# A change to a kernel

A Trainium2 kernel in raw Bass. Each change is traced through the code before it is run; then its result is given, and at the end why.

## The inputs

From the reference program:

~~~python
kernel_name = 'mk_conv_seq_d1_conv_nchw512_04e874'
_drawn_inputs = setup_inputs
def setup_inputs(seed: int = 0):
    np.random.seed(seed)
    _w = jnp.asarray
    def _rec_inputs():
        import jax
        import jax.numpy as jnp
        _gk = jax.random.key(seed)
        x = 7.22e-05 + 1 * jax.random.normal(jax.random.fold_in(_gk, 1), (16, 512, 32, 32), jnp.float32)
        return x
    x = _rec_inputs()
    def _L0_conv_setup():
        import jax, jax.numpy as jnp
        import numpy as np
        NUM_GROUPS = 32
        EPS = 1e-06
        def group_norm(x, gamma, beta):
            B, C, H, W = x.shape
            xg = x.reshape(B, NUM_GROUPS, C // NUM_GROUPS, H, W)
            mean = xg.mean(axis=(2, 3, 4), keepdims=True)
            var = xg.var(axis=(2, 3, 4), keepdims=True)
            xn = ((xg - mean) * jax.lax.rsqrt(var + EPS)).reshape(B, C, H, W)
            return xn * gamma[None, :, None, None] + beta[None, :, None, None]
        def conv1x1(x, w, b):
            return jnp.einsum('bchw,oc->bohw', x, w) + b[None, :, None, None]
        key = jax.random.key(seed)
        B, C, H, W = (16, 512, 32, 32)
        ks = jax.random.split(key, 12)
        s = 1.0 / np.sqrt(C)
        return {'x': jax.random.normal(ks[0], (B, C, H, W), dtype=jnp.float32), 'gn_gamma': jnp.ones((C,), dtype=jnp.float32), 'gn_beta': jnp.zeros((C,), dtype=jnp.float32), 'wq': jax.random.normal(ks[1], (C, C), dtype=jnp.float32) * s, 'bq': jnp.zeros((C,), dtype=jnp.float32), 'wk': jax.random.normal(ks[2], (C, C), dtype=jnp.float32) * s, 'bk': jnp.zeros((C,), dtype=jnp.float32), 'wv': jax.random.normal(ks[3], (C, C), dtype=jnp.float32) * s, 'bv': jnp.zeros((C,), dtype=jnp.float32), 'wp': jax.random.normal(ks[4], (C, C), dtype=jnp.float32) * s, 'bp': jnp.zeros((C,), dtype=jnp.float32)}
    _L0_conv_all = _L0_conv_setup()
    _L0_conv_in = {k: v for k, v in _L0_conv_all.items() if k in ('gn_gamma', 'gn_beta', 'wq', 'bq', 'wk', 'bk', 'wv', 'bv', 'wp', 'bp', )}
    del _L0_conv_all
    return {
        "x": x,
        "L0_conv_gn_gamma": _L0_conv_in["gn_gamma"],
        "L0_conv_gn_beta": _L0_conv_in["gn_beta"],
        "L0_conv_wq": _L0_conv_in["wq"],
        "L0_conv_bq": _L0_conv_in["bq"],
        "L0_conv_wk": _L0_conv_in["wk"],
        "L0_conv_bk": _L0_conv_in["bk"],
        "L0_conv_wv": _L0_conv_in["wv"],
        "L0_conv_bv": _L0_conv_in["bv"],
        "L0_conv_wp": _L0_conv_in["wp"],
        "L0_conv_bp": _L0_conv_in["bp"],
    }
def setup_inputs(seed=0):
    import zlib
    import numpy as np
    out = dict(_drawn_inputs(seed))
    spreads = {'L0_conv_gn_gamma': (1.0, 0.551),
     'L0_conv_gn_beta': (0.0, 0.1),
     'L0_conv_bq': (0.0, 0.8),
     'L0_conv_bk': (0.0, 0.8),
     'L0_conv_bv': (0.0, 0.1),
     'L0_conv_bp': (0.0, 0.1)}
    factors = {}
    for name, (base, spread) in spreads.items():
        noise = np.random.default_rng([zlib.crc32(name.encode()), seed]).standard_normal(out[name].shape)
        drawn = base * np.exp(spread * noise) if base else spread * noise
        out[name] = jnp.asarray(drawn.astype(out[name].dtype))
    for name, factor in factors.items():
        out[name] = (out[name] * factor).astype(out[name].dtype)
    return out
~~~

## The kernel

This version passes the check below. Parts that the changes do not touch are left out, as marked.

~~~python
from contextlib import ExitStack
import numpy as np
import concourse.bass as bass
from concourse import mybir
F32 = mybir.dt.float32
F32R = mybir.dt.float32r
ALU = mybir.AluOpType
# ... lines 8 to 14 stand in the diff
    NT = N // P
    HN = N // 2
    TH = NT // 2
    GROUP = C // 32
    EPS = 1e-6
    SCALE = float(C) ** -0.5
# ... lines 21 to 46 stand in the diff
    with ctx:
        def sb(name, shape, dt=F32):
            return ctx.enter_context(nc.sbuf_tensor(name, shape, dt))
        def sem(name):
            return ctx.enter_context(nc.semaphore(name))
        x_in = sb("x_in", [P, 2, N])
        xn_hi = [sb(f"xn_hi{p}", [P, KC, N], F32R) for p in range(2)]
# ... lines 54 to 70 stand in the diff
        u_bias = sb("u_bias", [P, KC])
        k_row = sb("k_row", [P, KC])
        o_bias = sb("o_bias", [P, KC])
# ... lines 74 to 77 left out
        t_bias = sb("t_bias", [P, 2, NT])
# ... lines 79 to 92 left out
        neg_shift = sb("neg_shift", [P, 2])
        row_sum = sb("row_sum", [P, 2])
        row_inv = sb("row_inv", [P, 2])
        with ExitStack() as early:
            w_q, w_k, w_v, w_pt = [early.enter_context(nc.sbuf_tensor(n, [P, KC, C], F32))
                                   for n in ("w_q", "w_k", "w_v", "w_pt")]
            x_0 = early.enter_context(nc.sbuf_tensor("x_0", [P, KC, N], F32))
            bias_dot = early.enter_context(nc.sbuf_tensor("bias_dot", [P, 3, C], F32))
        v_hi = sb("v_hi", [P, NT, C], F32R)
        v_lo = sb("v_lo", [P, NT, C], F32R)
# ... lines 103 to 122 stand in the diff
        s_uhi = sem("s_uhi")
        s_vhi = sem("s_vhi")
        s_exp = sem("s_exp")
        s_pthi = sem("s_pthi")
        s_free = sem("s_free")
        s_bias = sem("s_bias")
        s_bn = sem("s_bn")
        s_mv = sem("s_mv")
        s_mom1_hi = sem("s_mom1_hi")
        s_mom1 = sem("s_mom1")
# ... lines 133 to 136 left out
        s_mom2 = sem("s_mom2")
# ... lines 138 to 145 left out
        s_colout = sem("s_colout")
        s_max = sem("s_max")
# ... lines 148 to 153 stand in the diff
            return ap[bass.ds(b, 1), chunk * P:(chunk + 1) * P, n0:n0 + n].rearrange("a p i -> p (a i)")
        @block.sync
        def _(sp):
            def load_pair(b, pair):
                for j in range(2):
# ... lines 159 to 198 stand in the diff
            def step(instruction):
                instruction.then_inc(s_const, 1)
                done[0] += 1
# ... lines 202 to 213 stand in the diff
            pool.wait_ge(s_const, made)
            made = step(nc.gpsimd.affine_select(out=blocks, in_=blocks, compare_op=ALU.is_ge, fill=0.0, base=GROUP - 1,
                                                pattern=[[GROUP, P // GROUP], [0, GROUP]], channel_multiplier=-1))
# ... lines 217 to 219 left out
            for m in range(1 - NQ, NQ):
                made = step(nc.gpsimd.affine_select(out=diagonals, in_=diagonals, compare_op=ALU.not_equal, fill=1.0,
                                                    base=Q * m, pattern=[[-1, P]], channel_multiplier=1))
# ... lines 223 to 225 left out
            def root(s, n, at):
                pool.wait_ge(s_free, at + 1)
# ... lines 228 to 239 left out
        def _(pe):
            def product(acc, left_hi, left_lo, right_hi, right_lo, n, inc):
                for k in range(n):
                    nc.tensor.matmul(acc, left_hi(k), right_hi(k), start=(k == 0), stop=False)
                    nc.tensor.matmul(acc, left_hi(k), right_lo(k), start=False, stop=False)
# ... lines 245 to 282 stand in the diff
                            pix = slice(jh * HN, (jh + 1) * HN)
# ... lines 284 to 344 stand in the diff
                last.then_inc(s_acc, 1)
            pe.wait_ge(s_const, CONST_STEPS)
            pe.wait_ge(s_wq, 16)
            pe.wait_ge(s_wk, 16)
# ... lines 349 to 364 stand in the diff
                if j == 2:
# ... lines 366 to 372 stand in the diff
            body(B - 2, 0, True, False)
            body(B - 1, 1, False, False)
        @block.scalar
        def _(act):
            def split_x(b, p, chunk, src):
                act.wait_ge(s_y, KC * b + chunk + 1)
                nc.scalar.activation(xn_hi[p][:, chunk, :], src, ACT.Identity,
# ... lines 380 to 424 stand in the diff
            for g in range(KC):
                if g < 2:
# ... lines 427 to 430 left out
            for g in range(KC):
                split_u(g, *early_turn("U", g))
            for j in range(NT):
# ... lines 434 to 439 stand in the diff
            body(B - 2, 0, True, False)
            body(B - 1, 1, False, False)
        @block.vector
        def _(dve):
            def moments(src, k):
                for n in range(2):
                    last = nc.vector.bn_stats(bn[:, k, n * BN_OUT:(n + 1) * BN_OUT], src[:, n * HN:(n + 1) * HN])
                last.then_inc(s_bn, 1)
            def pair_moments(b, pair, j):
                dve.wait_ge(s_x[j], 16 * (set_of(b, pair)))
                moments(x_in[:, j, :], j)
            def aggregate(n):
                for k in range(n):
                    last = nc.vector.bn_aggr(mv[:, k, :], bn[:, k, :])
                last.then_inc(s_mv, 1)
            def split_moment(src, s, n, s_hi, s_lo):
                nc.vector.tensor_copy(mom[:, 0:n], src).then_inc(s_hi, 1)
                dve.wait_ge(s_hi, s + 1)
                nc.vector.tensor_tensor(mom[:, n:2 * n], src, mom[:, 0:n].bitcast(F32), ALU.subtract).then_inc(s_lo, 1)
            def split_mean(s, n):
                dve.wait_ge(s_mv, s + 1)
# ... lines 461 to 467 stand in the diff
                dve.wait_ge(s_free, at + 1)
                nc.vector.tensor_tensor(dev[:, 0:n], mv[:, 0:n, 0], mean[:, 0:n], ALU.subtract).then_inc(s_dev, 1)
                dve.wait_ge(s_dev, s + 1)
                nc.vector.tensor_tensor(sq[:, 0:n], dev[:, 0:n], dev[:, 0:n], ALU.mult).then_inc(s_sq, 1)
                dve.wait_ge(s_sq, s + 1)
                nc.vector.tensor_tensor(ex[:, 0:n], sq[:, 0:n], mv[:, 0:n, 1], ALU.add).then_inc(s_ex, 1)
                dve.wait_ge(s_ex, s + 1)
                split_moment(ex[:, 0:n], s, n, s_mom2_hi, s_mom2)
            def centre(s, n, k0, src):
                dve.wait_ge(s_rstd, s + 1)
                nc.vector.tensor_tensor(gain[:, 0:n], rstd[:, 0:n], vec[:, GAMMA, k0:k0 + n], ALU.mult).then_inc(s_gain, 1)
# ... lines 479 to 488 left out
            def add_kdot(b, chunk, src):
# ... lines 490 to 492 left out
                else:
                    dve.wait_ge(s_kdot, KC * b + chunk)
                    nc.vector.scalar_tensor_tensor(out=kdot[:], in0=src,
                                                   scalar=k_row[:, chunk:chunk + 1], in1=kdot[:], op0=ALU.mult,
                                                   op1=ALU.add).then_inc(s_kdot, 1)
            def partial_sums(n, src, width):
# ... lines 499 to 501 left out
                nc.vector.tensor_copy(col_hi[:, 0:width], kdot_q[:, 0:width]).then_inc(s_colhi, 1)
                dve.wait_ge(s_colhi, n + 1)
                nc.vector.tensor_tensor(col_lo[:, 0:width], kdot_q[:, 0:width], col_hi[:, 0:width].bitcast(F32),
                                        ALU.subtract).then_inc(s_collo, 1)
            def image_sums(b):
                dve.wait_ge(s_kdot, KC * b + KC)
                partial_sums(b + 2, kdot[:], N // Q)
            def read_columns(n, dst, width):
# ... lines 510 to 526 stand in the diff
                nc.vector.tensor_reduce(row_max[:, t % 2:t % 2 + 1], ps_e[:, t % 2, :], AX.X, ALU.max).then_inc(s_max, 1)
                dve.wait_ge(s_max, NT * b + t + 1)
                nc.vector.scalar_tensor_tensor(out=neg_shift[:, t % 2:t % 2 + 1], in0=row_max[:, t % 2:t % 2 + 1],
                                               scalar=t_bias[:, p, t:t + 1], in1=t_bias[:, p, t:t + 1], op0=ALU.add,
                                               op1=ALU.subtract, reverse1=True).then_inc(s_shift, 1)
            def normalise(b, t):
# ... lines 533 to 576 stand in the diff
                    centre(s, 2, 2 * pair, x_in)
                    split_x(bs, ps, 2 * pair, x_in[:, 0, :])
                for g in range(KC):
                    result(b, h, g, *at("O", h, g))
                    if stats and g == 0:
                        add_kdot(bs, 2 * pair, x_in[:, 0, :])
                        split_x(bs, ps, 2 * pair + 1, x_in[:, 1, :])
                    if stats and g == 1:
# ... lines 585 to 600 stand in the diff
                for k in range(KC):
                    if k == 0:
                        nc.vector.tensor_scalar(bias_dot[:, which, :], weight[:, 0, :], vec[:, column, 0:1], None,
                                                ALU.mult).then_inc(s_bdot, 1)
                    else:
                        dve.wait_ge(s_bdot, KC * which + k)
                        nc.vector.scalar_tensor_tensor(out=bias_dot[:, which, :], in0=weight[:, k, :],
                                                       scalar=vec[:, column, k:k + 1], in1=bias_dot[:, which, :],
                                                       op0=ALU.mult, op1=ALU.add).then_inc(s_bdot, 1)
# ... lines 610 to 637 left out
            dve.wait_ge(s_colout, 1)
            nc.vector.tensor_scalar(k_row[:], columns[:, 1, :], SCALE, None, ALU.mult).then_inc(s_bias, 1)
            nc.vector.tensor_scalar(u_bias[:], columns[:, 0, :], SCALE, None, ALU.mult).then_inc(s_bias, 1)
            nc.vector.tensor_tensor(k_tmp[:, 0, :], vec[:, BQ, :], vec[:, BK, :], ALU.mult).then_inc(s_bias, 1)
            dve.wait_ge(s_bias, 1)
            nc.vector.tensor_tensor(k_tmp[:, 1, :], k_row[:], vec[:, BETA, :], ALU.mult).then_inc(s_bias, 1)
            dve.wait_ge(s_bias, 4)
            nc.vector.tensor_reduce(k_sum[:], k_tmp[:], AX.X, ALU.add).then_inc(s_bias, 1)
            dve.wait_ge(s_bias, 5)
            nc.vector.scalar_tensor_tensor(out=k_const[:], in0=k_sum[:, 0:1], scalar=SCALE, in1=k_sum[:, 1:2],
                                           op0=ALU.mult, op1=ALU.add).then_inc(s_bias, 1)
            split_weight(m_hi, m_lo, 2, 1.0, KC + 2, *early_turn("M", 2))
# ... lines 650 to 661 stand in the diff
            aggregate(2)
            split_mean(1, 2)
            read_columns(1, columns[:, 0, :], KC)
            dve.wait_ge(s_colout, 2)
# ... lines 666 to 672 stand in the diff
                    spread(1, 2, *early_turn("S1", 1))
                if j == 4:
                    image_sums(0)
                if j == 5:
                    gathered(var, 2, *early_turn("S2", 1))
            centre(1, 2, 0, x_in)
            read_columns(2, t_bias[:, 0, :], NT)
# ... lines 680 to 685 stand in the diff
            body(B - 2, 0, True, False)
            body(B - 1, 1, False, False)
def kernel(**inputs):
# ... lines 689 to 694 left out
    arrays = {
# ... lines 696 to 700 left out
        "vecs": np.ascontiguousarray(np.stack(columns, axis=1)),
    }
# ... lines 703 to 708 stand in the diff
~~~

## The check

Each version is built for the chip and then run in the instruction-level simulator with its race detector on. The run must end, and the outputs must be finite and agree with the reference within bounds. A version can fail by a data race, a semaphore race, a deadlock, NaN or inf, wrong values, a read of memory that it has not written, or a refusal by the build. The simulator fills memory that was never written with NaN and refuses most reads of bytes that still belong to an earlier tile.

## Change 1, to the kernel above

~~~diff
--- before.py
+++ after.py
@@ -8,7 +8,7 @@
 ACT = mybir.ActivationFunctionType
 AX = mybir.AxisListType
 GAMMA, BETA, BQ, BK, BV, BP = range(6)
-def build(nc, x, wq, wk, wv, wpt, vecs, out):
+def build(nc, x, wq, wk, wv, wpt, vecs, scratch, out):
     B, C, N = x.shape
     P = 128
     KC = C // P
@@ -21,26 +21,27 @@
     BN_OUT = 6
     Q = 32
     NQ = P // Q
-    CONST_STEPS = 17
+    CONST_STEPS = 15
+    BANKS = 4
     def image_turns(has_next, has_next2):
-        return ([("S1", 0), ("S2", 0)] * has_next + [("U", 1, g) for g in range(KC)] + [("O", 0, g) for g in range(KC)]
-                + [("S1", 1), ("S2", 1)] * has_next2
-                + [("U", 0, g) for g in range(KC)] * has_next + [("O", 1, g) for g in range(KC)]
-                + [("V", j) for j in range(NT)] * has_next)
+        return ([("U", 1, 0), ("U", 1, 1)] + [("S1", 0)] * has_next + [("U", 1, 2), ("U", 1, 3)] + [("S2", 0)] * has_next
+                + [("O", 0, g) for g in range(KC)]
+                + [("U", 0, 0), ("U", 0, 1)] * has_next + [("S1", 1)] * has_next2 + [("U", 0, 2), ("U", 0, 3)] * has_next
+                + [("S2", 1)] * has_next2 + [("O", 1, g) for g in range(KC)] + [("V", j) for j in range(NT)] * has_next)
     TURNS = len(image_turns(True, True))
     FIRST = {what: n for n, what in enumerate(
         [("G", 0), ("G", 1), ("G", 2), ("S1", 0), ("G", 3), ("S2", 0)] + [("M", g) for g in range(KC)]
         + [("U", g) for g in range(KC)] + [("V", 0), ("V", 1), ("V", 2), ("S1", 1), ("V", 3), ("V", 4), ("V", 5),
                                            ("S2", 1), ("V", 6), ("V", 7)])}
-    assert TURNS % 2 == 0 and len(FIRST) % 2 == 0
+    assert TURNS % BANKS == 0 and len(FIRST) % BANKS == 0
     def turns(b, has_next=True, has_next2=True):
-        start = len(FIRST) + TURNS * b
+        start, shift = len(FIRST) + TURNS * b, 0
         if isinstance(b, int) and b == B - 1:
-            start += len(image_turns(True, False)) - TURNS
+            shift = len(image_turns(True, False)) - TURNS
         table = {what: n for n, what in enumerate(image_turns(has_next, has_next2))}
-        return lambda *what: (start + table[what], table[what] % 2)
+        return lambda *what: (start + shift + table[what], (shift + table[what]) % BANKS)
     def early_turn(*what):
-        return FIRST[what], FIRST[what] % 2
+        return FIRST[what], FIRST[what] % BANKS
     def set_of(b, pair):
         return 2 * b + pair - 1
     ctx = ExitStack()
@@ -54,17 +55,18 @@
         xn_lo = [sb(f"xn_lo{p}", [P, KC, N], F32R) for p in range(2)]
         u_hi = sb("u_hi", [P, KC, HN], F32R)
         u_lo = sb("u_lo", [P, KC, HN], F32R)
-        prob = sb("prob", [P, 2, N])
+        prob = sb("prob", [P, N])
+        blocks_out = sb("blocks_out", [P, NQ, NT, Q])
+        blocks_in = sb("blocks_in", [P, NQ, NT, Q])
         g_hi = sb("g_hi", [P, KC, C], F32R)
         g_lo = sb("g_lo", [P, KC, C], F32R)
         m_hi = sb("m_hi", [P, KC, C], F32R)
         m_lo = sb("m_lo", [P, KC, C], F32R)
-        res = sb("res", [P, KC, HN])
+        res = sb("res", [P, 2, HN])
         kdot = sb("kdot", [P, N])
         kdot_q = sb("kdot_q", [P, N // Q])
         col_hi = sb("col_hi", [P, N // Q], F32R)
         col_lo = sb("col_lo", [P, N // Q], F32R)
-        ident = sb("ident", [P, P])
         avg = sb("avg", [P, P], F32R)
         same = sb("same", [P, P], F32R)
         vec = sb("vec", [P, 6, KC])
@@ -103,20 +105,20 @@
         pt_hi = sb("pt_hi", [P, NT, HN], F32R)
         pt_lo = sb("pt_lo", [P, NT, HN], F32R)
         ps_e = ctx.enter_context(nc.psum_tensor("ps_e", [P, 2, N], F32))
-        ps_t = ctx.enter_context(nc.psum_tensor("ps_t", [P, N], F32))
-        ps_a = ctx.enter_context(nc.psum_tensor("ps_a", [P, 2, HN], F32))
+        ps_a = ctx.enter_context(nc.psum_tensor("ps_a", [P, BANKS, HN], F32))
         s_vec = sem("s_vec")
         s_wq, s_wk, s_wv, s_wpt = sem("s_wq"), sem("s_wk"), sem("s_wv"), sem("s_wpt")
         s_x0 = [sem(f"s_x0{k}") for k in range(KC)]
         s_x = [sem(f"s_x{j}") for j in range(2)]
-        s_res = [sem(f"s_res{g}") for g in range(KC)]
-        s_out = [sem(f"s_out{g}") for g in range(KC)]
+        s_res = [sem(f"s_res{g}") for g in range(2)]
+        s_out = [sem(f"s_out{g}") for g in range(2)]
+        s_spill = sem("s_spill")
+        s_fetch = sem("s_fetch")
         s_const = sem("s_const")
         s_var_eps = sem("s_var_eps")
         s_rstd = sem("s_rstd")
         s_acc = sem("s_acc")
         s_e = sem("s_e")
-        s_t = sem("s_t")
         s_col = sem("s_col")
         s_whi = sem("s_whi")
         s_xhi = sem("s_xhi")
@@ -148,6 +150,7 @@
         s_shift = sem("s_shift")
         s_inv = sem("s_inv")
         s_p = sem("s_p")
+        s_blocks = sem("s_blocks")
         s_ptlo = sem("s_ptlo")
         block = ctx.enter_context(nc.Block())
         def image_rows(ap, b, chunk, n0, n):
@@ -159,40 +162,66 @@
                     if not (isinstance(b, int) and b == 1 and pair == 0):
                         sp.wait_ge(s_kdot, KC * b + 2 * pair + j - 1)
                     sp.dma_start(x_in[:, j, :], image_rows(x, b, 2 * pair + j, 0, N)).then_inc(s_x[j], 16)
-            def load_residual(b, h):
+            def load_residual(b, h, g):
+                n = 2 * b + h
+                if not (isinstance(b, int) and b == 0 and h == 0 and g < 2):
+                    sp.wait_ge(s_out[g % 2], 16 * (2 * n + g // 2))
+                sp.dma_start(res[:, g % 2, :], image_rows(x, b, g, h * HN, HN)).then_inc(s_res[g % 2], 16)
+            def store(b, h, g, at):
+                sp.wait_ge(s_free, at("O", h, g)[0] + 1)
+                sp.dma_start(image_rows(out, b, g, h * HN, HN), res[:, g % 2, :]).then_inc(s_out[g % 2], 16)
+            def spill(b, t):
+                sp.wait_ge(s_blocks, NT * b + t + 1)
+                for q in range(NQ):
+                    sp.dma_start(scratch[t, :, :, q, :].rearrange("r b e -> b r e"),
+                                 blocks_out[q * Q:(q + 1) * Q, :, :, :].rearrange("b r t a -> b r (t a)")
+                                 ).then_inc(s_spill, 16)
+            def fetch(b, t):
+                sp.wait_ge(s_spill, 16 * NQ * (NT * b + t + 1))
+                if t % 2:
+                    sp.wait_ge(s_ptlo, NT * b + t)
+                sp.dma_start(blocks_in[:].rearrange("p q t a -> p (q t a)"),
+                             scratch[t].rearrange("r b q e -> (r b) (q e)")).then_inc(s_fetch, 16)
+            def half(b, h, at, tiles, load):
+                for n, (bt, t) in enumerate(tiles):
+                    spill(bt, t)
+                    if n < 3:
+                        fetch(bt, t)
                 for g in range(KC):
-                    if not (isinstance(b, int) and b == 0 and h == 0):
-                        sp.wait_ge(s_out[g], 16 * (2 * b + h))
-                    sp.dma_start(res[:, g, :], image_rows(x, b, g, h * HN, HN)).then_inc(s_res[g], 16)
-            def store(b, h, at):
-                for g in range(KC):
-                    sp.wait_ge(s_free, at("O", h, g)[0] + 1)
-                    sp.dma_start(image_rows(out, b, g, h * HN, HN), res[:, g, :]).then_inc(s_out[g], 16)
+                    store(b, h, g, at)
+                    if g < 2:
+                        load_residual(b, h, g + 2)
+                if len(tiles) == 4:
+                    fetch(*tiles[3])
+                if load:
+                    load_pair(*load)
             def body(b, has_next, has_next2):
                 at = turns(b, has_next, has_next2)
-                store(b, 0, at)
-                if has_next2:
-                    load_pair(b + 2, 0)
-                load_residual(b, 1)
-                store(b, 1, at)
-                if has_next2:
-                    load_pair(b + 2, 1)
+                half(b, 0, at, [(b, 2), (b, 3), (b, 4), (b, 5)], (b + 2, 0) if has_next2 else None)
+                for g in range(2):
+                    load_residual(b, 1, g)
+                half(b, 1, at, [(b, 6), (b, 7)] + [(b + 1, 0), (b + 1, 1)] * has_next, (b + 2, 1) if has_next2 else None)
                 if has_next:
-                    load_residual(b + 1, 0)
+                    for g in range(2):
+                        load_residual(b + 1, 0, g)
             sp.dma_start(vec[:], vecs).then_inc(s_vec, 16)
             sp.dma_start(w_q[:], wq.rearrange("(k p) c -> p k c", p=P)).then_inc(s_wq, 16)
             for k in range(KC):
                 sp.dma_start(x_0[:, k, :], image_rows(x, 0, k, 0, N)).then_inc(s_x0[k], 16)
             load_pair(1, 0)
-            load_residual(0, 0)
+            for g in range(2):
+                load_residual(0, 0, g)
             load_pair(1, 1)
+            for t in range(2):
+                spill(0, t)
+                fetch(0, t)
             with nc.sync.Fori(0, B // 2 - 1) as i:
                 for p in range(2):
                     body(2 * i + p, True, True)
             body(B - 2, True, False)
             body(B - 1, False, False)
-            for g in range(KC):
-                sp.wait_ge(s_out[g], 16 * 2 * B)
+            for g in range(2):
+                sp.wait_ge(s_out[g], 16 * 4 * B)
         @block.gpsimd
         def _(pool):
             done = [0]
@@ -202,12 +231,9 @@
                 return done[0]
             step(nc.gpsimd.memset(eps[:], EPS))
             step(nc.gpsimd.memset(half_neg[:], -0.5))
-            step(nc.gpsimd.memset(ident[:], 0.0))
             step(nc.gpsimd.memset(kdot[:, 0:P], 1.0 / GROUP))
             made = step(nc.gpsimd.memset(kdot[:, P:2 * P], 0.0))
             pool.wait_ge(s_const, made)
-            step(nc.gpsimd.affine_select(out=ident[:], in_=ident[:], compare_op=ALU.not_equal, fill=1.0, base=0,
-                                         pattern=[[-1, P]], channel_multiplier=1))
             blocks = kdot[:, 0:P].rearrange("p (g c) -> p g c", c=GROUP)
             made = step(nc.gpsimd.affine_select(out=blocks, in_=blocks, compare_op=ALU.is_ge, fill=0.0, base=0,
                                                 pattern=[[-GROUP, P // GROUP], [0, GROUP]], channel_multiplier=1))
@@ -245,38 +271,44 @@
                     last = nc.tensor.matmul(acc, left_lo(k), right_hi(k), start=False, stop=(k == n - 1))
                 last.then_inc(inc, 1)
             def bank(index):
-                return ps_a[:, index % 2, :]
+                return ps_a[:, index, :]
             def u_turn(b, p, h, g, at, index):
                 pe.wait_ge(s_xlo, KC * b + KC)
-                pe.wait_ge(s_free, at - 1)
+                pe.wait_ge(s_free, at - BANKS + 1)
                 cols = slice(g * P, (g + 1) * P)
                 pix = slice(h * HN, (h + 1) * HN)
                 product(bank(index), lambda k: g_hi[:, k, cols], lambda k: g_lo[:, k, cols],
                         lambda k: xn_hi[p][:, k, pix], lambda k: xn_lo[p][:, k, pix], KC, s_acc)
             def v_turn(p, j, at, index):
-                pe.wait_ge(s_free, at - 1)
+                pe.wait_ge(s_free, at - BANKS + 1)
                 pix = slice(j * P, (j + 1) * P)
                 product(bank(index), lambda k: xn_hi[p][:, k, pix], lambda k: xn_lo[p][:, k, pix],
                         lambda k: m_hi[:, k, :], lambda k: m_lo[:, k, :], KC, s_acc)
             def o_turn(b, h, g, at, index):
                 pe.wait_ge(s_ptlo, NT * b + TH * h + TH)
-                pe.wait_ge(s_free, at - 1)
+                pe.wait_ge(s_free, at - BANKS + 1)
                 cols = slice(g * P, (g + 1) * P)
                 product(bank(index), lambda j: v_hi[:, j, cols], lambda j: v_lo[:, j, cols],
                         lambda j: pt_hi[:, j, :], lambda j: pt_lo[:, j, :], NT, s_acc)
             def column_sums(n, width):
                 pe.wait_ge(s_collo, n + 1)
-                if isinstance(n, int) and n:
-                    pe.wait_ge(s_colout, n)
-                nc.tensor.matmul(ps_t[:, 0:width], same[:], col_hi[:, 0:width], start=True, stop=False)
-                nc.tensor.matmul(ps_t[:, 0:width], same[:], col_lo[:, 0:width], start=False, stop=True).then_inc(s_col, 1)
+                out_ps = ps_e[:, 0, 0:width]
+                nc.tensor.matmul(out_ps, same[:], col_hi[:, 0:width], start=True, stop=False)
+                nc.tensor.matmul(out_ps, same[:], col_lo[:, 0:width], start=False, stop=True).then_inc(s_col, 1)
             def average(waited, s, n, at, index):
                 pe.wait_ge(waited, s + 1)
-                pe.wait_ge(s_free, at - 1)
+                if not isinstance(at, int) or at >= BANKS:
+                    pe.wait_ge(s_free, at - BANKS + 1)
                 nc.tensor.matmul(bank(index)[:, 0:2 * n], avg[:], mom[:, 0:2 * n], start=True, stop=True).then_inc(s_acc, 1)
-            def scores(b, p, t):
+            def scores(b, p, t, u_turns=None):
+                if t == 0:
+                    pe.wait_ge(s_colout, b + 3)
+                if not (isinstance(b, int) and b == 0 and t < 2):
+                    pe.wait_ge(s_exp, NT * b + t - 1)
                 tile = slice(t % TH * P, (t % TH + 1) * P)
                 for k in range(KC):
+                    if u_turns:
+                        pe.wait_ge(s_free, u_turns[k] + 1)
                     for left, right, start, stop in ((u_hi, xn_hi[p], k == 0, False), (u_hi, xn_lo[p], False, False),
                                                      (u_lo, xn_hi[p], False, k == KC - 1)):
                         for jh in range(2):
@@ -284,61 +316,42 @@
                             last = nc.tensor.matmul(ps_e[:, t % 2, pix], left[:, k, tile], right[:, k, pix],
                                                     start=start, stop=stop)
                 last.then_inc(s_e, 1)
-            def transposes(b, t):
-                pe.wait_ge(s_p, NT * b + t + 1)
-                if t % TH:
-                    pe.wait_ge(s_ptlo, NT * b + t)
-                for j in range(NT):
-                    cols = slice(j * P, (j + 1) * P)
-                    last = nc.tensor.transpose(ps_t[:, cols], prob[:, t % 2, cols], ident[:])
-                last.then_inc(s_t, 1)
             def body(b, p, has_next, has_next2):
                 at = turns(b, has_next, has_next2)
-                scores(b, p, 0)
-                scores(b, p, 1)
-                transposes(b, 0)
                 scores(b, p, 2)
-                transposes(b, 1)
-                if has_next:
-                    average(s_mom1, set_of(b + 1, 1), 2, *at("S1", 0))
                 scores(b, p, 3)
-                transposes(b, 2)
+                for g in range(KC):
+                    u_turn(b, p, 1, g, *at("U", 1, g))
+                    if has_next and g == 1:
+                        average(s_mom1, set_of(b + 1, 1), 2, *at("S1", 0))
+                scores(b, p, 4, [at("U", 1, g)[0] for g in range(KC)])
                 if has_next:
                     average(s_mom2, set_of(b + 1, 1), 2, *at("S2", 0))
-                for g in range(KC):
-                    u_turn(b, p, 1, g, *at("U", 1, g))
-                    if g == KC - 2:
-                        transposes(b, 3)
+                scores(b, p, 5)
                 for g in range(KC):
                     o_turn(b, 0, g, *at("O", 0, g))
-                scores(b, p, 4)
+                scores(b, p, 6)
+                scores(b, p, 7)
                 if has_next:
-                    column_sums(b + 3, N // Q)
-                scores(b, p, 5)
-                if has_next:
-                    pe.wait_ge(s_colout, b + 4)
-                transposes(b, 4)
-                scores(b, p, 6)
-                transposes(b, 5)
-                if has_next2:
-                    average(s_mom1, set_of(b + 2, 0), 2, *at("S1", 1))
-                scores(b, p, 7)
-                transposes(b, 6)
-                if has_next2:
-                    average(s_mom2, set_of(b + 2, 0), 2, *at("S2", 1))
-                for g in range(KC):
-                    if has_next:
+                    for g in range(KC):
                         u_turn(b + 1, 1 - p, 0, g, *at("U", 0, g))
-                    if g == KC - 2:
-                        transposes(b, 7)
+                        if has_next2 and g == 1:
+                            average(s_mom1, set_of(b + 2, 0), 2, *at("S1", 1))
+                        if g == 2:
+                            pe.wait_ge(s_exp, NT * b + NT - 1)
+                            column_sums(b + 3, N // Q)
+                    scores(b + 1, 1 - p, 0, [at("U", 0, g)[0] for g in range(KC)])
+                    if has_next2:
+                        average(s_mom2, set_of(b + 2, 0), 2, *at("S2", 1))
+                    scores(b + 1, 1 - p, 1)
                 for g in range(KC):
                     o_turn(b, 1, g, *at("O", 1, g))
                 if has_next:
                     for j in range(NT):
                         v_turn(1 - p, j, *at("V", j))
-            def weight_product(left, right, g, index):
-                if index >= 2:
-                    pe.wait_ge(s_free, index - 1)
+            def weight_product(left, right, g, at, index):
+                if at >= BANKS:
+                    pe.wait_ge(s_free, at - BANKS + 1)
                 for k in range(KC):
                     last = nc.tensor.matmul(bank(index), left[:, k, g * P:(g + 1) * P], right[:, k, :],
                                             start=(k == 0), stop=(k == KC - 1))
@@ -349,16 +362,17 @@
             for g in range(KC):
                 if g == 3:
                     average(s_mom1, 0, KC, *early_turn("S1", 0))
-                weight_product(w_q, w_k, g, FIRST[("G", g)])
+                weight_product(w_q, w_k, g, *early_turn("G", g))
             average(s_mom2, 0, KC, *early_turn("S2", 0))
             pe.wait_ge(s_wv, 16)
             pe.wait_ge(s_wpt, 16)
             for g in range(KC):
-                weight_product(w_v, w_pt, g, FIRST[("M", g)])
+                weight_product(w_v, w_pt, g, *early_turn("M", g))
                 if g == 1:
                     column_sums(0, 2 * C // Q)
             for g in range(KC):
                 u_turn(0, 0, 0, g, *early_turn("U", g))
+            pe.wait_ge(s_colout, 1)
             column_sums(1, C // Q)
             for j in range(NT):
                 v_turn(0, j, *early_turn("V", j))
@@ -366,7 +380,10 @@
                     average(s_mom1, 1, 2, *early_turn("S1", 1))
                 if j == 5:
                     average(s_mom2, 1, 2, *early_turn("S2", 1))
+            pe.wait_ge(s_colout, 2)
             column_sums(2, N // Q)
+            scores(0, 0, 0)
+            scores(0, 0, 1)
             with nc.tensor.Fori(0, B // 2 - 1) as i:
                 for p in range(2):
                     body(2 * i + p, p, True, True)
@@ -380,45 +397,55 @@
                                      bias=vec[:, BETA, chunk:chunk + 1]).then_inc(s_xhi, 1)
             def split_u(g, at, index):
                 act.wait_ge(s_acc, at + 1)
-                nc.scalar.activation(u_hi[:, g, :], ps_a[:, index % 2, :], ACT.Identity,
+                nc.scalar.activation(u_hi[:, g, :], ps_a[:, index, :], ACT.Identity,
                                      bias=u_bias[:, g:g + 1]).then_inc(s_uhi, 1)
             def split_v(j, at, index):
                 act.wait_ge(s_acc, at + 1)
-                nc.scalar.activation(v_hi[:, j, :], ps_a[:, index % 2, :], ACT.Copy).then_inc(s_vhi, 1)
+                nc.scalar.activation(v_hi[:, j, :], ps_a[:, index, :], ACT.Copy).then_inc(s_vhi, 1)
             def exponent(b, t):
                 act.wait_ge(s_shift, NT * b + t + 1)
-                nc.scalar.activation(prob[:, t % 2, :], ps_e[:, t % 2, :], ACT.Exp, bias=neg_shift[:, t % 2:t % 2 + 1],
+                nc.scalar.activation(prob[:], ps_e[:, t % 2, :], ACT.Exp, bias=neg_shift[:, t % 2:t % 2 + 1],
                                      accum_out=row_sum[:, t % 2:t % 2 + 1]).then_inc(s_exp, 1)
             def split_pt(b, t):
-                act.wait_ge(s_t, NT * b + t + 1)
+                act.wait_ge(s_fetch, 16 * (NT * b + t + 1))
                 cols = slice(t % TH * P, (t % TH + 1) * P)
-                nc.scalar.activation(pt_hi[:, :, cols], ps_t[:].rearrange("p (j i) -> p j i", i=P),
-                                     ACT.Copy).then_inc(s_pthi, 1)
-            def half(b, h, at, u_half, u_turns, chunks):
-                for t in range(TH * h, TH * h + TH):
-                    if t % TH:
-                        split_pt(b, t - 1)
-                    exponent(b, t)
+                nc.scalar.activation(pt_hi[:, :, cols].rearrange("p t (q a) -> p t q a", a=Q),
+                                     blocks_in[:].rearrange("p q t a -> p t q a"), ACT.Copy).then_inc(s_pthi, 1)
+            def half(b, h, at, tiles, next_split, u_turns, chunks):
+                if next_split:
+                    split_pt(*next_split)
+                exponent(*tiles[0])
+                exponent(*tiles[1])
                 for g in range(KC):
+                    if g == KC - 1:
+                        split_pt(*tiles[0])
                     if u_turns:
-                        split_u(g, *at("U", u_half, g))
-                    if g == KC - 2:
-                        split_pt(b, TH * h + TH - 1)
+                        split_u(g, *at("U", 1 - h, g))
+                split_pt(*tiles[1])
+                for tile in tiles[2:]:
+                    exponent(*tile)
                 for bx, px, chunk in chunks:
                     split_x(bx, px, chunk, x_in[:, chunk % 2, :])
+                act.wait_ge(s_acc, at("O", h, KC - 1)[0] + 1)
+                if len(tiles) == 4:
+                    split_pt(*tiles[2])
             def body(b, p, has_next, has_next2):
                 at = turns(b, has_next, has_next2)
-                half(b, 0, at, 1, True, [(b + 1, 1 - p, c) for c in (2, 3)] if has_next else [])
-                half(b, 1, at, 0, has_next, [(b + 2, p, c) for c in (0, 1)] if has_next2 else [])
+                half(b, 0, at, [(b, 2), (b, 3), (b, 4), (b, 5)], None, True,
+                     [(b + 1, 1 - p, c) for c in (2, 3)] if has_next else [])
+                half(b, 1, at, [(b, 6), (b, 7)] + [(b + 1, 0), (b + 1, 1)] * has_next, (b, 5), has_next,
+                     [(b + 2, p, c) for c in (0, 1)] if has_next2 else [])
                 if has_next:
                     for j in range(NT):
                         split_v(j, *at("V", j))
+                        if j == 1:
+                            split_pt(b + 1, 1)
             act.dma_start(w_k[:], wk.rearrange("(k p) c -> p k c", p=P)).then_inc(s_wk, 16)
             act.dma_start(w_v[:], wv.rearrange("(k p) c -> p k c", p=P)).then_inc(s_wv, 16)
             act.dma_start(w_pt[:], wpt.rearrange("(k p) c -> p k c", p=P)).then_inc(s_wpt, 16)
             def split_weight(dst, g, scale, at, index):
                 act.wait_ge(s_acc, at + 1)
-                nc.scalar.activation(dst[:, g, :], ps_a[:, index % 2, :], ACT.Copy, scale=scale).then_inc(s_whi, 1)
+                nc.scalar.activation(dst[:, g, :], ps_a[:, index, :], ACT.Copy, scale=scale).then_inc(s_whi, 1)
             for g in range(KC):
                 split_weight(g_hi, g, SCALE, *early_turn("G", g))
             act.wait_ge(s_vec, 16)
@@ -434,6 +461,10 @@
                 split_v(j, *early_turn("V", j))
             for j in range(2):
                 split_x(1, 1, j, x_in[:, j, :])
+            exponent(0, 0)
+            exponent(0, 1)
+            split_pt(0, 0)
+            split_pt(0, 1)
             with nc.scalar.Fori(0, B // 2 - 1) as i:
                 for p in range(2):
                     body(2 * i + p, p, True, True)
@@ -461,7 +492,7 @@
                 split_moment(mv[:, 0:n, 0], s, n, s_mom1_hi, s_mom1)
             def gathered(dst, n, at, index):
                 dve.wait_ge(s_acc, at + 1)
-                nc.vector.tensor_reduce(dst[:, 0:n], ps_a[:, index % 2, 0:2 * n].rearrange("p (s k) -> p k s", s=2),
+                nc.vector.tensor_reduce(dst[:, 0:n], ps_a[:, index, 0:2 * n].rearrange("p (s k) -> p k s", s=2),
                                         AX.X, ALU.add).then_inc(s_free, 1)
             def spread(s, n, at, index):
                 gathered(mean, n, at, index)
@@ -510,17 +541,17 @@
                 dve.wait_ge(s_col, n + 1)
                 for q in range(NQ):
                     rows = slice(q * Q, (q + 1) * Q)
-                    last = nc.vector.tensor_copy(dst[rows, :], ps_t[rows, 0:NQ * width].rearrange(
+                    last = nc.vector.tensor_copy(dst[rows, :], ps_e[rows, 0, 0:NQ * width].rearrange(
                         "p (j q) -> p j q", q=NQ)[:, :, q])
                 last.then_inc(s_colout, 1)
             def split_u(b, h, g, index):
                 dve.wait_ge(s_uhi, 2 * KC * b + KC * h + g + 1)
-                nc.vector.scalar_tensor_tensor(out=u_lo[:, g, :], in0=ps_a[:, index % 2, :], scalar=u_bias[:, g:g + 1],
+                nc.vector.scalar_tensor_tensor(out=u_lo[:, g, :], in0=ps_a[:, index, :], scalar=u_bias[:, g:g + 1],
                                                in1=u_hi[:, g, :].bitcast(F32), op0=ALU.add,
                                                op1=ALU.subtract).then_inc(s_free, 1)
             def split_v(b, j, index):
                 dve.wait_ge(s_vhi, NT * b + j + 1)
-                nc.vector.tensor_tensor(v_lo[:, j, :], ps_a[:, index % 2, :], v_hi[:, j, :].bitcast(F32),
+                nc.vector.tensor_tensor(v_lo[:, j, :], ps_a[:, index, :], v_hi[:, j, :].bitcast(F32),
                                         ALU.subtract).then_inc(s_free, 1)
             def shift(b, p, t):
                 dve.wait_ge(s_e, NT * b + t + 1)
@@ -533,44 +564,64 @@
                 dve.wait_ge(s_exp, NT * b + t + 1)
                 nc.vector.reciprocal(row_inv[:, t % 2:t % 2 + 1], row_sum[:, t % 2:t % 2 + 1]).then_inc(s_inv, 1)
                 dve.wait_ge(s_inv, NT * b + t + 1)
-                nc.vector.tensor_scalar(prob[:, t % 2, :], prob[:, t % 2, :], row_inv[:, t % 2:t % 2 + 1], None,
-                                        ALU.mult).then_inc(s_p, 1)
+                nc.vector.tensor_scalar(prob[:], prob[:], row_inv[:, t % 2:t % 2 + 1], None, ALU.mult).then_inc(s_p, 1)
+            def transpose_blocks(b, t):
+                if not (isinstance(b, int) and b == 0 and t == 0):
+                    dve.wait_ge(s_spill, 16 * NQ * (NT * b + t))
+                dve.wait_ge(s_p, NT * b + t + 1)
+                nc.vector.transpose(blocks_out[:].rearrange("p q t a -> p t q a"),
+                                    prob[:].rearrange("p (t q a) -> p t q a", q=NQ, a=Q)).then_inc(s_blocks, 1)
             def split_pt(b, t):
                 dve.wait_ge(s_pthi, NT * b + t + 1)
                 cols = slice(t % TH * P, (t % TH + 1) * P)
-                nc.vector.tensor_tensor(pt_lo[:, :, cols], ps_t[:].rearrange("p (j i) -> p j i", i=P),
-                                        pt_hi[:, :, cols].bitcast(F32), ALU.subtract).then_inc(s_ptlo, 1)
+                nc.vector.tensor_tensor(pt_lo[:, :, cols].rearrange("p t (q a) -> p t q a", a=Q),
+                                        blocks_in[:].rearrange("p q t a -> p t q a"),
+                                        pt_hi[:, :, cols].rearrange("p t (q a) -> p t q a", a=Q).bitcast(F32),
+                                        ALU.subtract).then_inc(s_ptlo, 1)
             def result(b, h, g, at, index):
                 dve.wait_ge(s_acc, at + 1)
-                dve.wait_ge(s_res[g], 16 * (2 * b + h + 1))
-                nc.vector.scalar_tensor_tensor(out=res[:, g, :], in0=ps_a[:, index % 2, :], scalar=o_bias[:, g:g + 1],
-                                               in1=res[:, g, :], op0=ALU.add, op1=ALU.add).then_inc(s_free, 1)
-            def half(b, p, h, at, stats, u_of, keys):
+                dve.wait_ge(s_res[g % 2], 16 * (4 * b + 2 * h + g // 2 + 1))
+                nc.vector.scalar_tensor_tensor(out=res[:, g % 2, :], in0=ps_a[:, index, :], scalar=o_bias[:, g:g + 1],
+                                               in1=res[:, g % 2, :], op0=ALU.add, op1=ALU.add).then_inc(s_free, 1)
+            def half(b, p, h, at, tiles, next_split, stats, u_of):
                 s = set_of(*stats) if stats else None
-                for n in range(TH):
-                    t = TH * h + n
-                    shift(b, p, t)
-                    if n:
-                        split_pt(b, t - 1)
-                    if stats and n < 2:
-                        pair_moments(*stats, n)
-                    if stats and n == 1:
-                        dve.wait_ge(s_bn, 2 * s + 4)
-                    if stats and n == 3:
+                def softmax(n, split=None, moment=None):
+                    bt, pt, t = tiles[n]
+                    shift(bt, pt, t)
+                    if split:
+                        split_pt(*split)
+                    if moment is not None:
+                        pair_moments(*stats, moment)
+                        if moment == 1:
+                            dve.wait_ge(s_bn, 2 * s + 4)
+                    normalise(bt, t)
+                    return bt, t
+                transpose_blocks(*softmax(0, split=next_split, moment=0 if stats else None))
+                last = softmax(1, moment=1 if stats else None)
+                if stats:
+                    aggregate(2)
+                    split_mean(s, 2)
+                if u_of:
+                    split_u(*u_of, 0, at("U", 1 - h, 0)[1])
+                transpose_blocks(*last)
+                if u_of:
+                    split_u(*u_of, 1, at("U", 1 - h, 1)[1])
+                if stats:
+                    spread(s, 2, *at("S1", h))
+                if u_of:
+                    split_u(*u_of, 2, at("U", 1 - h, 2)[1])
+                    if h == 1:
+                        read_columns(b + 3, t_bias[:, 1 - p, :], NT)
+                split_pt(tiles[0][0], tiles[0][2])
+                if u_of:
+                    split_u(*u_of, 3, at("U", 1 - h, 3)[1])
+                if len(tiles) == 4:
+                    transpose_blocks(*softmax(2, split=(tiles[1][0], tiles[1][2])))
+                    if stats:
                         gathered(var, 2, *at("S2", h))
-                    normalise(b, t)
-                    if keys and n == 0:
-                        read_columns(b + 3, t_bias[:, 1 - p, :], NT)
-                    if stats and n == 1:
-                        aggregate(2)
-                        split_mean(s, 2)
-                    if stats and n == 2:
-                        spread(s, 2, *at("S1", h))
-                for g in range(KC):
-                    if u_of:
-                        split_u(*u_of, g, at("U", 1 - h, g)[1])
-                    if g == KC - 2:
-                        split_pt(b, TH * h + TH - 1)
+                    transpose_blocks(*softmax(3))
+                else:
+                    split_pt(tiles[1][0], tiles[1][2])
                 if stats:
                     bs, pair = stats
                     ps = (1 - p) if h == 0 else p
@@ -585,16 +636,21 @@
                         add_kdot(bs, 2 * pair + 1, x_in[:, 1, :])
                     if stats and g == 2 and pair == 1:
                         image_sums(bs)
+                if len(tiles) == 4:
+                    split_pt(tiles[2][0], tiles[2][2])
             def body(b, p, has_next, has_next2):
                 at = turns(b, has_next, has_next2)
-                half(b, p, 0, at, (b + 1, 1) if has_next else None, (b, 1), False)
-                half(b, p, 1, at, (b + 2, 0) if has_next2 else None, (b + 1, 0) if has_next else None, has_next)
+                half(b, p, 0, at, [(b, p, t) for t in (2, 3, 4, 5)], None, (b + 1, 1) if has_next else None, (b, 1))
+                half(b, p, 1, at, [(b, p, 6), (b, p, 7)] + [(b + 1, 1 - p, 0), (b + 1, 1 - p, 1)] * has_next, (b, 5),
+                     (b + 2, 0) if has_next2 else None, (b + 1, 0) if has_next else None)
                 if has_next:
                     for j in range(NT):
                         split_v(b + 1, j, at("V", j)[1])
+                        if j == 1:
+                            split_pt(b + 1, 1)
             def split_weight(dst_hi, dst_lo, g, scale, n, at, index):
                 dve.wait_ge(s_whi, n + 1)
-                nc.vector.scalar_tensor_tensor(out=dst_lo[:, g, :], in0=ps_a[:, index % 2, :], scalar=scale,
+                nc.vector.scalar_tensor_tensor(out=dst_lo[:, g, :], in0=ps_a[:, index, :], scalar=scale,
                                                in1=dst_hi[:, g, :].bitcast(F32), op0=ALU.mult,
                                                op1=ALU.subtract).then_inc(s_free, 1)
             def bias_product(which, weight, column):
@@ -650,12 +706,12 @@
             split_weight(m_hi, m_lo, 3, 1.0, KC + 3, *early_turn("M", 3))
             dve.wait_ge(s_wpt, 16)
             bias_product(2, w_pt, BV)
-            split_u(0, 0, 0, FIRST[("U", 0)])
-            split_u(0, 0, 1, FIRST[("U", 1)])
+            split_u(0, 0, 0, early_turn("U", 0)[1])
+            split_u(0, 0, 1, early_turn("U", 1)[1])
             dve.wait_ge(s_bdot, 3 * KC)
             partial_sums(1, bias_dot[:, 2, :], C // Q)
-            split_u(0, 0, 2, FIRST[("U", 2)])
-            split_u(0, 0, 3, FIRST[("U", 3)])
+            split_u(0, 0, 2, early_turn("U", 2)[1])
+            split_u(0, 0, 3, early_turn("U", 3)[1])
             for j in range(2):
                 pair_moments(1, 0, j)
             dve.wait_ge(s_bn, KC + 2)
@@ -666,7 +722,7 @@
             nc.vector.tensor_tensor(o_bias[:], columns[:, 0, :], vec[:, BP, :], ALU.add).then_inc(s_bias, 1)
             dve.wait_ge(s_bias, 6)
             for j in range(NT):
-                split_v(0, j, FIRST[("V", j)])
+                split_v(0, j, early_turn("V", j)[1])
                 if j < KC:
                     add_kdot(0, j, x_0[:, j, :])
                 if j == 2:
@@ -680,6 +736,12 @@
             for j in range(2):
                 split_x(1, 1, j, x_in[:, j, :])
                 add_kdot(1, j, x_in[:, j, :])
+            for t in range(2):
+                shift(0, 0, t)
+                normalise(0, t)
+                transpose_blocks(0, t)
+            for t in range(2):
+                split_pt(0, t)
             with nc.vector.Fori(0, B // 2 - 1) as i:
                 for p in range(2):
                     body(2 * i + p, p, True, True)
@@ -703,6 +765,7 @@
     nc = bacc.Bacc("TRN2", target_bir_lowering=False, num_devices=1)
     args = [nc.dram_tensor(n, a.shape, mybir.dt.from_np(a.dtype), kind="ExternalInput").ap() for n, a in arrays.items()]
     out = nc.dram_tensor("out", (b, c, h * w), F32, kind="ExternalOutput").ap()
-    build(nc, *args, out)
+    scratch = nc.dram_tensor("scratch", (h * w // 128, 4, 32, 4, h * w // 4), F32, kind="Internal").ap()
+    build(nc, *args, scratch, out)
     result = run_bass_kernel_spmd(nc, [arrays], core_ids=[0])
     return result.results[0]["out"].reshape(b, c, h, w)
~~~

### Trace

1. Hunks in order.
 - Signature gains `scratch`; `CONST_STEPS` 17→15; `BANKS = 4`; turn order interleaves S1/S2 with U; indices are now mod 4.
 - Buffers: `prob` to one slot, new `blocks_out`/`blocks_in`, `res` to 2 slots, `ident` gone. PSUM: `ps_t` gone, `ps_a` 4 banks. `s_t` gone; `s_spill`, `s_fetch`, `s_blocks` new.
 - SP: residuals per chunk, `spill`, `fetch`, new `half`.
 - Pool: two `ident` steps removed. PE: column sums go to `ps_e[:, 0]`, transposes removed, scores run ahead into the next image.
 - ACT and DVE: new `half`; `split_pt` reads `blocks_in`; DVE 32×32 `transpose_blocks`; early softmax of tiles 0 and 1. Host: an Internal DRAM tensor.

2. Space. With P=128, C=512, N=1024: KC=4, NT=8, HN=512, NQ=4. PSUM: `ps_e` 2·1024·4 = 8 KiB plus `ps_a` 4·512·4 = 8 KiB, exactly 16 KiB. SBUF change: prob −4, res −4, ident −0.5, blocks +8 KiB, so −0.5 KiB. Constants: one `memset` and one `affine_select` step removed, 17−2 = 15.

3. Do the blocks land right? The DVE transpose gives `blocks_out[B*32+c, q, t, r] = prob[B*32+r, t*128+q*32+c]`. Spill of partition block B writes `scratch[tile][q][c][B][t,r]`. Fetch puts that at partition q*32+c, free (B, t, r). `split_pt` places it at `pt[q*32+c, t, B*32+r]`, the transpose needed. Scratch is (8,4,32,4,256), 256 = NT·Q. Every SBUF-side pattern keeps partitions in dim 0.

4. Operand legality. The transpose and both splits use three free dims (8,4,32). The Trainium skill's DVE scalar-operand page names the two-tensor layout as three 3-D patterns; `blocks_in` needs three free dims, and `pt` collapses further. For the DVE transpose the skill states 32×32 blocks SBUF→SBUF; it does not spell out fp32 or multi-dim patterns, so a residual risk stays. No GpSimd or DMA operand is in PSUM.

5. Turn counts. FIRST: 6+4+4+10 = 24. TURNS: 4+2+4+4+2+4+8 = 28. Both divide by 4. For b=15 the shift is 26−28 = −2, and index (−2+n)%4 equals the absolute turn mod 4. Does every engine follow the order? PE half 0: U0, U1, S1, U2, U3, S2, O. DVE: `split_u` 0, 1, `spread`, `split_u` 2, 3, `gathered(var)`, results. Same. Half 1 and V agree. A turn waits `at - BANKS + 1`, so turn n needs n−4 freed; early, turn 4 (G3) waits 1 and turn 5 waits 2.

6. Is `s_spill` met by mixed increments? Four DMAs add 64 per tile. `transpose_blocks` of tile n waits 64·n before overwriting `blocks_out`, and `spill` n waits `s_blocks` n+1. Hence spill n cannot start before all of spill n−1 landed; each waited 64(n+1) is the full sum. No partial count can pass.

7. `blocks_in` reuse: fetch has an explicit `s_ptlo` wait only for odd t. Is even t open? Tile 2: `spill(b,2)` precedes on SP and waits `s_blocks` from `transpose_blocks(b,2)`, after DVE `split_pt(b,1)` (previous body, V stage j==1, or the prologue). Tile 4: `softmax(2, split=tiles[1])` runs `split_pt(b,3)` before that transpose. Tile 6: `next_split` is (b,5). Tile (b+1,0): split (b,7). DVE is strict FIFO, and `split_pt` waits `s_pthi`, covering ACT's read. Odd t=3, 5, 7 wait `s_ptlo` 8b+3, 8b+5, 8b+7. All closed.

8. Single `prob`: `exponent` t+1 waits only `s_shift`. The shift of t+1 comes after `transpose_blocks(t)` in every branch: after tile 0 directly, tile 1's transpose precedes `softmax(2)`, tile 3's precedes the next half, and the prologue keeps the order. That shift additionally waits `s_max` from an earlier DVE op, also behind the transpose. Closed.

9. Scores and PSUM slots. Tile t waits `s_exp` ≥ 8b+t−1, meaning exponent t−2 finished; this also protects `neg_shift`. `column_sums(b+3)` writes slot 0 after `s_exp` ≥ 8b+7 (tile 6 read). The next `scores(b+1,·,0)` waits `s_colout` ≥ b+4, which `read_columns(b+3)` supplies. Early: sums 1 and 2 wait 1 and 2, and scores(0,0,0) waits 3. The last also stands behind all early `split_u` on DVE, so u is ready without `u_turns`. It likewise orders `t_bias` before `shift`.

10. u, xn, v, pt reuse. U half 1 accumulates after scores 3 on PE, so overwriting `u_hi` follows its last reader; scores 4 waits each `u_turns[k]`. xn[p] for b+2 is written after ACT's `exponent(b+1,1)`, which needs scores issued after (b,7). `pt_hi` tile (b,4) is written after ACT waits `s_acc` of O g=3; tile 5 follows later on ACT. V follows O half 1 on PE. The prologue's `pt` may overlay `x_0`/`bias_dot`; the DVE reads shown precede the first shift, and allocation details are partly left out.

11. Deadlock walk, b=0 half 0. DVE: shift 2, normalise 2, transpose 2 (`s_spill` ≥128, tiles 0–1). Softmax 3; `split_u` 0; transpose 3 waits 192, and SP has issued spill 2. SP then stands in fetch 3 for `s_ptlo` ≥3; DVE reaches `split_pt(0,2)` after `split_u` 2, and ACT splits tile 2 before its `split_u` 3, so it releases. Tile 4: PE waits `s_free`, released by `split_u` 3. Transpose 4 waits 256, spill 3 issued. Transpose 5 waits 320, spill 4 issued. O waits `s_ptlo` ≥4, given before. Results 0 and 1 free; SP stores 0, loads 2, stores 1, loads 3; results 2 and 3 proceed. Then `fetch(0,5)` waits `s_ptlo` 5 from the trailing `split_pt(0,4)`.

12. Half 1: PE needs S1 before U2, then column sums (exponent 6 is early on ACT), then U3. DVE calls `read_columns` after `split_u` 2, no cycle. Fetch (1,1) follows stores; ACT and DVE take it at V j==1. For b=15, half 1 has two tiles: spill/fetch 6, 7, and the else branch splits tile 7 before O. For b=14, no stats, 4 tiles, still consistent.

13. Residual semaphores: result waits 16(4b+2h+g//2+1), loads per slot 4b+2h before the half; reload waits 2n+g//2 stores; the end waits 16·4·16 on each. Balanced. Scratch reuse by b+1 follows `split_pt(b,t)`, which implies the fetch landed.

14. Weighing: no fault was found. The riskiest new access is even-t `fetch` without an explicit wait, closed by `spill`'s `sp.wait_ge(s_blocks, ...)` behind `split_pt` on DVE. What remains is the builder's treatment of the patterned fp32 transpose. The forecast is a pass.

Verdict before the run: it passes the check (chance of passing: 80 in 100).

### Result

The version passed the check.

## Why change 1 passed

A near version failed with a data race:

~~~text
PsumBankConflict: PSUM bank conflict (core 0): PE WRITE(ps_a) and the earlier Activation READ(ps_a) both use PSUM bank 4, partitions 0-31, and nothing orders them: the earlier instruction is Activation instruction #570 and engine PE is only synchronized with Activation instructions through #568.
Prior Instruction I-4129 : ACT Activation wait:S[s_acc]>=441 out=[dt.float32r@v_hi_set+3072:[[4096, 128], [1, 512]]] in=[dt.float32@ps_a_set:[[2048, 128], [1, 512]], 0, 1, 0] func=ActivationFunctionType.Copy  update:S[s_vhi]++1
[cut]
~~~

From that version to this one:

~~~diff
--- before.py
+++ after.py
@@ -36,9 +36,9 @@
     assert TURNS % BANKS == 0 and len(FIRST) % BANKS == 0
     def turns(b, has_next=True, has_next2=True):
-        start = len(FIRST) + TURNS * b
+        start, shift = len(FIRST) + TURNS * b, 0
         if isinstance(b, int) and b == B - 1:
-            start += len(image_turns(True, False)) - TURNS
+            shift = len(image_turns(True, False)) - TURNS
         table = {what: n for n, what in enumerate(image_turns(has_next, has_next2))}
-        return lambda *what: (start + table[what], table[what] % BANKS)
+        return lambda *what: (start + shift + table[what], (shift + table[what]) % BANKS)
     def early_turn(*what):
         return FIRST[what], FIRST[what] % BANKS
~~~

The place most likely to break is the bank of a `ps_a` turn in the last image. A turn waits `pe.wait_ge(s_free, at - BANKS + 1)`, so turn n is protected only against turns up to n−4. Its bank must therefore be its global turn number mod 4. That rule follows from the code.

Image B−2 = 14 has no S1/S2 in its second half. It takes 26 turns instead of 28, so image 15 starts at 24 + 28·15 − 2 = 442, and 442 mod 4 = 2. This version puts `shift` into both the turn and `(shift + table[what]) % BANKS`, which gives bank 2. That bank was last used by turn 438 (V4 of image 14), and the wait for 439 covers it.

The near version shifted only `start` and kept `table[what] % BANKS`, so turn 442 went to bank 0. Its wait for 439 covers turns only up to 438, while bank 0 was last used by turn 440.

The message fits. `s_acc>=441` is turn 440, V6; `v_hi_set+3072` is 6·512; PSUM bank 4 is `ps_a` bank 0, behind the four banks of `ps_e`. Activation #570 against #568 is V6 against V4. The PE instruction is cut from the print; it is likely the first U turn of image 15. The Trainium skill's PSUM page says a TensorE write beside a ScalarE read in one bank and quadrant collides.

The trace in hindsight. Step 5 decided it: "the shift is 26−28 = −2, and index (−2+n)%4 equals the absolute turn mod 4". Recounted, image 15 starts at 442, which is 2 mod 4, as −2 is. The step closed exactly the fault of the near version, though step 14 named the even-t `fetch` as the riskiest access instead. The counts of 24 and 28 turns and the 64 per tile on `s_spill` also hold. The doubt in step 4 over the patterned fp32 transpose is settled for the build and the simulator only; a chip run is not run. Step 10 rested partly on left-out lines for the reuse of `x_0` and `bias_dot`.

To carry over. When a ring of PSUM banks is indexed by a turn number and guarded by a wait on turn n−BANKS, check that every trip that follows a shortened turn list, here the last image after image 14, shifts the bank index by the same amount as the semaphore count.
